# A change to a kernel

A Trainium2 kernel in Tile. Each change is traced through the code before it is run; then its result is given, and at the end why.

## The inputs

From the reference program:

~~~python
kernel_name = 'mk_metaformer_d2_conv_nchw128_0a6681'
~~~

The reference program's inputs, by name, type and shape:

~~~text
x: float32 [2, 128, 64, 64]
L0_conv_b1_offw: float32 [2, 128, 1, 1]
L0_conv_b1_offb: float32 [2]
L0_conv_b1_modw: float32 [1, 128, 1, 1]
L0_conv_b1_modb: float32 [1]
L0_conv_b1_regw: float32 [256, 128, 1, 1]
L0_conv_b1_gng: float32 [256]
L0_conv_b1_gnb: float32 [256]
L0_conv_b2_offw: float32 [2, 128, 1, 1]
L0_conv_b2_offb: float32 [2]
L0_conv_b2_modw: float32 [1, 128, 1, 1]
L0_conv_b2_modb: float32 [1]
L0_conv_b2_regw: float32 [256, 128, 1, 1]
L0_conv_b2_gng: float32 [256]
L0_conv_b2_gnb: float32 [256]
L0_conv_b3_offw: float32 [18, 128, 3, 3]
L0_conv_b3_offb: float32 [18]
L0_conv_b3_modw: float32 [9, 128, 3, 3]
L0_conv_b3_modb: float32 [9]
L0_conv_b3_regw: float32 [256, 128, 3, 3]
L0_conv_b3_gng: float32 [256]
L0_conv_b3_gnb: float32 [256]
L0_conv_b4_offw: float32 [98, 128, 7, 7]
L0_conv_b4_offb: float32 [98]
L0_conv_b4_modw: float32 [49, 128, 7, 7]
L0_conv_b4_modb: float32 [49]
L0_conv_b4_regw: float32 [256, 128, 7, 7]
L0_conv_b4_gng: float32 [256]
L0_conv_b4_gnb: float32 [256]
L0_conv_pool_w: float32 [256, 128, 1, 1]
L0_conv_pool_gng: float32 [256]
L0_conv_pool_gnb: float32 [256]
L0_conv_fuse_w: float32 [128, 1280, 1, 1]
L0_conv_fuse_gng: float32 [128]
L0_conv_fuse_gnb: float32 [128]
L0_ffn_router_w: float32 [128, 8]
L0_ffn_router_b: float32 [8]
L0_ffn_expert_w: float32 [8, 128, 128]
L0_ffn_expert_b: float32 [8, 128]
L1_conv_in_proj_w: float32 [512, 128]
L1_conv_dwconv_w: float32 [512, 1, 5, 5]
L1_conv_conv1d_w: float32 [256, 1, 4]
L1_conv_conv1d_b: float32 [256]
L1_conv_x_proj_w: float32 [40, 256]
L1_conv_dt_proj_w: float32 [256, 8]
L1_conv_dt_proj_b: float32 [256]
L1_conv_A_log: float32 [256, 16]
L1_conv_D: float32 [256]
L1_conv_out_proj_w: float32 [128, 256]
L1_conv_ca_fc1_w: float32 [16, 256]
L1_conv_ca_fc2_w: float32 [256, 16]
L1_conv_sa_conv_w: float32 [1, 2, 7]
L1_ffn_gate_w: float32 [64, 128]
L1_ffn_gate_b: float32 [64]
L1_ffn_weight1: float32 [64, 129, 512]
L1_ffn_weight2: float32 [64, 513, 128]
~~~

## The kernel

This version passes the check below. Parts that the changes do not touch are left out, as marked.

~~~python
# ... lines 1 to 6 stand in the diff
from concourse._compat import with_exitstack
F32 = mybir.dt.float32
I32 = mybir.dt.int32
AF = mybir.ActivationFunctionType
ALU = mybir.AluOpType
AX = mybir.AxisListType
PSUM = bass.MemoryType.PSUM
ET = mybir.EngineType
DRAM = bass.MemoryType.DRAM
P = 128
B = 2
C = 128
H = W = 64
N = H * W
NT = N // P
GT = 4
# ... lines 23 to 25 left out
NG = NT // GT
BRANCH = [(1, 0), (1, 0), (3, 1), (7, 3)]
TAPS = [(j, ky, kx, p) for j, (k, p) in enumerate(BRANCH) for ky in range(k) for kx in range(k)]
NTAP = len(TAPS)
# ... lines 30 to 32 left out
TW = H + 3
# ... lines 34 to 37 left out
LC = 512
# ... lines 39 to 44 left out
    (0.48989460429305826, -0.507486399893158, 0.7424575539234817),
    (0.5868072547341634, 0.09425357983670994, 0.991116262687965),
    (0.7107812553701236, 0.7469326608428299, 0.44209160016625004),
]
class Env:
    def __init__(self, tc, ctx, d):
        self.tc, self.nc, self.d = tc, tc.nc, d
        cp = ctx.enter_context(tc.tile_pool(name="const", bufs=1))
        nc = self.nc
# ... lines 54 to 62 stand in the diff
    nc.vector.tensor_scalar(out, var, eps, None, ALU.add)
    nc.scalar.activation(out, out, AF.Sqrt)
    yield
    yield
    nc.vector.reciprocal(out, out)
def token_norm_gen(env, pool, tag, src, dst, eps):
    nc = env.nc
    st = pool.tile([P, GT, 6], F32, name=tag + "_st", tag=tag + "_st")
    mv = pool.tile([P, GT, 2], F32, name=tag + "_mv", tag=tag + "_mv")
    rs = pool.tile([P, GT], F32, name=tag + "_rs", tag=tag + "_rs")
    for j in range(GT):
        nc.vector.bn_stats(st[:, j, :], src[:, j, :])
        nc.vector.bn_aggr(mv[:, j, :], st[:, j, :])
    yield from rstd_gen(nc, rs, mv[:, :, 1], eps)
    for j in range(GT):
        nc.vector.tensor_scalar(
            dst[:, j, :], src[:, j, :], mv[:, j, 0:1], rs[:, j : j + 1], ALU.subtract, ALU.mult
        )
    yield
def token_norm(*args):
    for _ in token_norm_gen(*args):
        pass
def transpose4(nc, ident, ps, srcs):
    for j, s in enumerate(srcs):
        nc.tensor.transpose(ps[:, j, :], s, ident)
def group_coefs_gen(env, pool, pp, mv, gamma, beta, gm, k, eps, tag):
    nc = env.nc
    new = lambda t: pool.tile([P, k], F32, name=f"{tag}_{t}", tag=f"{tag}_{t}")
# ... lines 91 to 94 left out
    for _ in range(4):
# ... lines 96 to 101 left out
    for _ in range(4):
        yield
    nc.vector.tensor_copy(v, ps[:, 1, :])
    yield from rstd_gen(nc, v, v, eps)
# ... lines 106 to 110 left out
class Side:
    def __init__(self):
        self.todo = deque()
    def add(self, *gens):
        self.todo.extend(gens)
    def step(self):
        while self.todo:
            try:
                next(self.todo[0])
                return
            except StopIteration:
                self.todo.popleft()
    def drain(self):
        while self.todo:
            self.step()
def mixed(gens, n):
    todo, live = deque(gens), deque()
    while todo or live:
        if todo and len(live) < n:
            live.append(todo.popleft())
        gen = live.popleft()
        try:
            next(gen)
            live.append(gen)
            yield
        except StopIteration:
            pass
def together(gens, n):
    for _ in mixed(gens, n):
        pass
class L0Conv:
    def __init__(self, env, ctx, x1):
        tc, nc, d = env.tc, env.nc, env.d
        self.env, self.x1 = env, x1
        pool = lambda name, bufs, **kw: ctx.enter_context(tc.tile_pool(name=name, bufs=bufs, **kw))
        wp = pool("l0w", 1)
        self.dp = pool("l0d", 1, space=DRAM)
        self.gn = wp.tile([P, 2, 10], F32, name="gn")
        self.gnf = wp.tile([P, 2], F32, name="gnf")
        self.stats = [wp.tile([P, 8, NG, 6], F32, name=f"stats{b}") for b in range(B)]
        self.xm = [wp.tile([P, 1], F32, name=f"xm{b}") for b in range(B)]
        self.table = [self.dp.tile([TW * TW, 4 * C], F32, name=f"table{b}", tag=f"table{b}") for b in range(B)]
        self.yd = [self.dp.tile([8, P, N], F32, name=f"yd{b}", tag=f"yd{b}") for b in range(B)]
        self.xp = [self.dp.tile([P, H + 6, W + 6], F32, name=f"xp{b}", tag=f"xp{b}") for b in range(B)]
        self.fd = [self.dp.tile([P, N], F32, name=f"fd{b}", tag=f"fd{b}") for b in range(B)]
        dram = lambda name, shape, dt: self.dp.tile(shape, dt, name=name, tag=name)
        self.w4d = {(1, g): dram(f"w4d{g}", [P, GT, NTAP, 4], F32) for g in range(NG)}
        self.idxd = {(1, g): dram(f"idxd{g}", [P, GT, NTAP], I32) for g in range(NG)}
        self.normed = set()
    def open_offsets(self, pool):
        wp = pool("l0a", 1)
        self.wcen = wp.tile([P, NO], F32, name="wcen")
        self.wring = wp.tile([P, 8, 174], F32, name="wring")
        self.wout = wp.tile([P, 40, 147], F32, name="wout")
        self.obias = wp.tile([P, NO], F32, name="obias")
        self.base = wp.tile([P, OT, 2 * NTAP], F32, name="base")
        self.ring = wp.tile([P, 7, RS + 1, W], F32, name="ring")
        self.padc = [wp.tile([P, 8, W + 6], F32, name=f"padc{i}") for i in range(2)]
        self.xsum = wp.tile([P, NG], F32, name="xsum")
        self.sp = pool("l0n", 1)
        self.op = pool("l0o", 1)
    def load_weights(self):
        nc, d = self.env.nc, self.env.d
        nc.scalar.dma_start(out=self.wcen, in_=d["wcen"])
        nc.scalar.dma_start(out=self.wring, in_=d["wring"])
        nc.scalar.dma_start(out=self.wout, in_=d["wout"])
        nc.scalar.dma_start(out=self.obias, in_=d["obias"].partition_broadcast(P))
# ... lines 178 to 219 stand in the diff
        nc.scalar.copy(at, pb.rearrange("p j (y x) -> p (j y) x", x=W))
        for dy in range(2):
            for dx in range(2):
                q = 2 * dy + dx
                to = tab[2 - dy : 2 - dy + H, 2 - dx : 2 - dx + W, q * C : (q + 1) * C]
                to = to.rearrange("(t two) x c -> two x t c", two=2)
                for yl in range(2):
                    nc.sync.dma_start(
# ... lines 228 to 235 stand in the diff
        nc = self.env.nc
        xm = self.xm[b]
        nc.vector.tensor_reduce(xm, self.xsum, AX.X, ALU.add)
# ... lines 239 to 250 stand in the diff
                    todo[0] = wait - 1, what
                else:
                    todo.popleft()
# ... lines 254 to 268 stand in the diff
            for k in range(GT):
                mats = self.products(2 * k)
                for i in range(7):
# ... lines 272 to 278 stand in the diff
                if k % OT == 0:
                    raw = self.op.tile([P, OT, NO], F32, name="raw")
                end = None
                if k % OT == OT - 1:
                    o = slice(k - OT + 1, k + 1)
                    store = (b, g, idx, w4) if dst is None and k == GT - 1 else None
                    end = functools.partial(
                        self.corners, g * GT + k - OT + 1, raw, idx[:, o, :], w4[:, o, :, :], store
                    )
# ... lines 288 to 296 stand in the diff
        self.env.nc.sync.dma_start(out=stage[:, :n, :], in_=self.xp[b][:, y0 : y0 + n, :])
        return stage
    def to_ring(self, stage, s, n):
        nc = self.env.nc
        for kx in range(7):
            nc.scalar.copy(self.ring[:, kx, s : s + n, :], stage[:, :n, kx : kx + W])
        if s == 0 and n == 2:
            nc.scalar.copy(self.ring[:, :, RS, :], self.ring[:, :, 0, :])
    def products(self, r0):
        nc = self.env.nc
        self.p_f.rotate(-1)
        po = self.po = self.p_f[0].tile([P, NO], F32, name="po")
# ... lines 309 to 311 left out
        mm = functools.partial
        todo = [mm(nc.tensor.matmul, po, win(3, 3), self.wcen, start=True, stop=False)]
        for i, (ky, kx) in enumerate(RING):
            todo.append(mm(nc.tensor.matmul, po[:, 6:], win(ky, kx), self.wring[:, i, :], start=False, stop=False))
        for i, (ky, kx) in enumerate(OUTER):
            last = i == len(OUTER) - 1
            todo.append(mm(nc.tensor.matmul, po[:, 33:], win(ky, kx), self.wout[:, i, :], start=False, stop=last))
        return todo
    def corners(self, t0, raw, idx, w4, store):
        nc, sp = self.env.nc, self.op
        yxm = sp.tile([P, 3, OT, NTAP], F32, name="yxm")
        for i, (k, _) in enumerate(BRANCH):
# ... lines 324 to 336 left out
        pos = yxm[:, 0:2, :, :].rearrange("p s j t -> p (s j t)")
        nc.vector.tensor_scalar(pos, pos, -2.0, H + 0.5, ALU.max, ALU.min)
# ... lines 339 to 343 left out
        nc.vector.tensor_copy(ii, pos)
        nc.vector.tensor_copy(fl, ii)
        yield
        nc.vector.tensor_tensor(up, fl, pos, ALU.is_gt)
        nc.vector.tensor_tensor(fl, fl, up, ALU.subtract)
        yield
        nc.vector.tensor_tensor(fr, pos, fl, ALU.subtract)
# ... lines 351 to 359 left out
        nc.vector.tensor_scalar(row, fl[:, 0:n], float(TW), float(2 * TW + 2), ALU.mult, ALU.add)
        nc.vector.tensor_tensor(idx.rearrange("p j t -> p (j t)"), row, fl[:, n:], ALU.add)
# ... lines 362 to 368 left out
        if store:
            b, g, idx, w4 = store
            nc.sync.dma_start(out=self.idxd[b, g], in_=idx)
            nc.sync.dma_start(out=self.w4d[b, g], in_=w4)
        yield
    def new_group(self, pool):
        w4 = pool.tile([P, GT, NTAP, 4], F32, name="w4")
        idx = pool.tile([P, GT, NTAP], I32, name="idx")
        return idx, w4
    def load_group(self, b, g):
        nc = self.env.nc
        idx, w4 = self.new_group(self.ip)
        nc.sync.dma_start(out=idx, in_=self.idxd[b, g])
        nc.sync.dma_start(out=w4, in_=self.w4d[b, g])
        return idx, w4
    def run(self, build, after):
        env, tc, nc = self.env, self.env.tc, self.env.nc
        pools = lambda ctx: lambda name, bufs, **kw: ctx.enter_context(tc.tile_pool(name=name, bufs=bufs, **kw))
        with ExitStack() as ctx:
            pool = pools(ctx)
            self.rp, self.regw = pool("l0rw", 1), {}
            self.ip = pool("l0i", 2)
            self.vp = pool("l0v", 6)
            self.stp = pool("l0s", 2)
            self.pending = []
            first = ctx.enter_context(ExitStack())
# ... lines 395 to 425 stand in the diff
            ahead = {}
            def runs():
                for g in range(1, NG):
                    ahead[g] = self.new_group(self.ip)
                    yield 0, g, ahead[g]
                    yield 1, g - 1, None
                yield 1, NG - 1, None
            conv.add(self.offset_stream(runs()))
            for g in range(NG):
                self.sample(0, g, *cur, conv, rest, 2 if g else 3)
                cur = ahead.get(g + 1)
            conv.drain()
            rest.drain()
            psum.close()
            first.close()
            side = ctx.enter_context(tc.tile_pool(name="l0ps", bufs=2, space=PSUM))
            rest.add(after(0, side))
            cur = self.load_group(1, 0)
            for g in range(NG):
                nxt = self.load_group(1, g + 1) if g + 1 < NG else None
                self.sample(1, g, *cur, conv, rest, 2)
                cur = nxt
            for f in self.late:
                f()
            for _, f in self.pending:
                f()
            self.pending = []
# ... lines 453 to 473 stand in the diff
                nc.vector.tensor_tensor(up, up, w, ALU.mult)
                for j in range(0, GT, 2):
                    two = slice(j, j + 2)
                    low = self.p_r.tile([P, 2, 2, C], F32, name="low")
                    w = pw[:, two, tw, 2:4].unsqueeze(3).to_broadcast([P, 2, 2, C])
                    nc.vector.tensor_tensor(low, v4[:, two, 2:4, :], w, ALU.mult)
                    nc.vector.tensor_tensor(up[:, two], up[:, two], low, ALU.add)
                pt = self.p_t.tile([P, GT, P], F32, name="pst")
# ... lines 482 to 493 left out
                self.late.append(functools.partial(self.product, b, g, br, t, st))
                if len(self.late) > 2:
                    self.late.popleft()()
                due = [f for n, f in self.pending if n == 0]
                self.pending = [(n - 1, f) for n, f in self.pending if n]
                for f in due:
                    f()
                conv.step()
                for _ in range(pace):
                    rest.step()
    def product(self, b, g, br, t, st):
# ... lines 505 to 507 left out
        if first:
            self.out = [self.p_o.tile([P, 512], F32, name="out") for _ in range(2)]
# ... lines 510 to 518 left out
        if t % CH == CH - 1 and c in (0, 1, 3, 4) and not (b == B - 1 and g == NG - 1 and c > 2):
            self.pending.append((4, functools.partial(self.load_chunk, c + 3 if c < 3 else c - 3)))
        if last:
            for half in range(2):
# ... lines 523 to 526 left out
                self.pending.append((4, functools.partial(nc.vector.bn_stats, self.stats[b][:, r, g, :], ys)))
    def finish(self, b, fp, sp, pp, cs):
        env, nc, d = self.env, self.env.nc, self.env.d
        x1, stats, xm = self.x1[b], self.stats[b], self.xm[b]
        ps = lambda shape, name: pp.tile(shape, F32, name=name, tag="m")
        fw = fp.tile([P, 10, C], F32, name="fw")
        pw = fp.tile([P, 256], F32, name="pwl")
        nc.sync.dma_start(out=fw, in_=d["fuse_w"])
        nc.sync.dma_start(out=pw, in_=d["pool_w"])
        mv = fp.tile([P, 10, 2], F32, name="mv")
        while self.made[b] < NG * NTAP or self.pending:
# ... lines 538 to 544 left out
        for half in range(2):
            nc.tensor.matmul(px[:, half : half + 1], pw[:, half * P : (half + 1) * P], xm, start=True, stop=True)
        nc.vector.tensor_copy(mv[:, 8:10, 0], px)
        yield
        coefs = group_coefs_gen(env, fp, pp, mv, self.gn[:, 0, :], self.gn[:, 1, :], env.gm16, 10, 1e-5, "ga")
        sc, sh = yield from coefs
# ... lines 551 to 561 left out
        nk = N // cs
# ... lines 563 to 570 left out
        for _ in range(3):
            yield
        held = deque()
        for g in range(nk):
            cut = slice(g * cs, (g + 1) * cs)
            yc = ycs.pop(g)
# ... lines 577 to 593 left out
        for _ in range(2):
# ... lines 595 to 601 left out
        def residual(g):
            cut = slice(g * 512, (g + 1) * 512)
            xc = sp.tile([P, 512], F32, name="xr", bufs=2)
# ... lines 605 to 615 left out
        yield from mixed([residual(g) for g in range(NG)], 2)
class L0Ffn:
    def __init__(self, env, dp, wp, gp):
        nc, d = env.nc, env.d
        self.env, self.dp, self.gp = env, dp, gp
# ... lines 621 to 630 left out
    def group(self, b, g, x1, x2, sp, pp):
        env, nc = self.env, self.env.nc
# ... lines 633 to 635 left out
        xc = sp.tile([P, GT, P], F32, name="xc")
# ... lines 637 to 642 left out
        for _ in range(2 + more):
            yield
        xn = sp.tile([P, GT, C], F32, name="xn")
        yield from token_norm_gen(env, sp, "n1", xt, xn, 1e-5)
        pb = bank([P, GT, P], "pb")
        transpose4(nc, env.ident, pb, [xn[:, j, :] for j in range(GT)])
# ... lines 649 to 654 left out
        for _ in range(2 + more):
# ... lines 656 to 658 left out
        nc.vector.tensor_tensor(lg, pl, self.rb.unsqueeze(1).to_broadcast([P, GT, E0]), ALU.add)
        s1 = sp.tile([P, GT], F32, name="s1")
        nc.vector.tensor_reduce(s1, lg, AX.X, ALU.max)
        nc.vector.tensor_tensor(lg, lg, s1.unsqueeze(2).to_broadcast([P, GT, E0]), ALU.subtract)
# ... lines 663 to 667 left out
        nc.vector.tensor_tensor(lg, lg, s1.unsqueeze(2).to_broadcast([P, GT, E0]), ALU.mult)
        mine = lg.unsqueeze(3).to_broadcast(big)
        other = lg.unsqueeze(2).to_broadcast(big)
# ... lines 671 to 675 left out
        nc.vector.tensor_tensor(eq, eq, self.tri.unsqueeze(1).to_broadcast(big), ALU.mult)
# ... lines 677 to 684 left out
        nc.vector.tensor_tensor(gate, gate, s1.unsqueeze(2).to_broadcast([P, GT, E0]), ALU.mult)
# ... lines 686 to 691 left out
        gd = self.dp.tile([E0, 512], F32, name=f"gd{b}_{g}", tag=f"gd{b}_{g}")
# ... lines 693 to 695 left out
        for _ in range(3 + 4 * more):
            yield
        flat = xnt.rearrange("p j t -> p (j t)").unsqueeze(1)
        h = E0 - self.gp
        if self.gp:
            nc.gpsimd.tensor_tensor(gb[:, h:, :], gb[:, h:, :], flat.to_broadcast([P, E0 - h, 512]), ALU.mult)
        for e in range(0, h, 2):
            nc.vector.tensor_tensor(
                gb[:, e : e + 2, :], gb[:, e : e + 2, :], flat.to_broadcast([P, 2, 512]), ALU.mult
            )
            yield
        po = bank([P, GT, C], "po")
        for j in range(GT):
            cut = slice(j * P, (j + 1) * P)
            for e in range(E0):
                nc.tensor.matmul(
                    po[:, j, :], gb[:, e, cut], self.ew[:, e * C : (e + 1) * C], start=e == 0, stop=False
# ... lines 713 to 716 left out
        for _ in range(1 + 2 * more):
# ... lines 718 to 721 left out
PH, PW = 8, 6
KP = (PH + 4) * (PW + 4)
NI, NJ = H // PH, (W + PW - 1) // PW
# ... lines 725 to 730 left out
def view(ap, offset, dims):
    return bass.AP(ap.tensor, ap.offset + offset, [list(ap.ap[0])] + [list(x) for x in dims])
def position_matrices(env, pos):
    nc, w = env.nc, env.d["dwconv_w"]
    n = KP * NPOS * CG
    flat = pos.rearrange("o p s c -> o p (s c)")
    for o in range(512 // CG):
        for at in range(0, NPOS * CG, 512):
            nc.sync.dma_start(out=flat[o, :, at : at + 512], in_=env.zero[:KP, :512])
            if at % 1024:
                yield
    for t in range(25):
        dy, dx = divmod(t, 5)
        for o in range(512 // CG):
            to = bass.AP(
                pos.tensor,
                pos.offset + o * n + (dy * (PW + 4) + dx) * NPOS * CG,
                [[((PW + 4) * NPOS + PW) * CG, PH], [(NPOS + 1) * CG, PW], [1, CG]],
            )
            src = w[t : t + 1, o * CG : (o + 1) * CG].unsqueeze(1).to_broadcast([1, PW, CG])
            nc.sync.dma_start(out=to, in_=src.to_broadcast([PH, PW, CG]))
            yield
class L1Conv:
    def __init__(self, env, dp, wp, x2, x3):
# ... lines 755 to 765 stand in the diff
        self.dtb = load("dt_proj_b", [P, 2])
        self.A = load("A_log", [P, 2, DS])
        self.D = load("D", [P, 2])
# ... lines 769 to 774 stand in the diff
        nc.scalar.activation(self.A, self.A, AF.Exp)
        nc.vector.tensor_scalar(self.A, self.A, -1.0, None, ALU.mult)
        self.xsd = [self.dp.tile([256, 3 + N], F32, name=f"xsd{b}", tag=f"xsd{b}") for b in range(B)]
        self.zsd = [self.dp.tile([256, N], F32, name=f"zsd{b}", tag=f"zsd{b}") for b in range(B)]
        self.att = [self.dp.tile([2, N + 6], F32, name=f"att{b}", tag=f"att{b}") for b in range(B)]
        self.sad = [self.dp.tile([1, N], F32, name=f"sad{b}", tag=f"sad{b}") for b in range(B)]
# ... lines 781 to 790 stand in the diff
        held = deque()
        def later(*todo):
            held.append(todo)
            if len(held) > 2:
                for f in held.popleft():
                    f()
        def last():
            while held:
# ... lines 799 to 802 left out
        copy = lambda out, in_: functools.partial(nc.scalar.copy, out, in_)
        ipw = sp.tile([P, 512], F32, name="ipw", bufs=1)
        nc.sync.dma_start(out=ipw, in_=d["in_proj_w"])
        hs = sp.tile([P, NJ, H + 4, PW + 4], F32, name="hs", bufs=1)
# ... lines 807 to 811 left out
        yield from mixed([self.norm(b, g, hs, sp, bank) for g in range(NG)], 2)
        yg = CG if b == 0 else 2 * CG
        zst = sp.tile([NPATCH, 2, 256 // yg, NPOS], F32, name="zst", bufs=1)
        for o in range(512 // CG):
# ... lines 816 to 819 left out
            nc.sync.dma_start(out=tm, in_=self.pos[o])
# ... lines 821 to 830 left out
            yield from last()
# ... lines 832 to 839 left out
            yield from last()
# ... lines 841 to 843 left out
            for py in range(PH):
                img = sp.tile([yg, NI, W], F32, name="img", tag="io", bufs=3)
                at = (o + 1) * CG % 256 or 256
                ch = slice(at - yg, at)
                dst = self.xsd[b][ch, 3:] if x_half else self.zsd[b][ch, :]
                dst = dst.rearrange("c (i y x) -> c y i x", y=PH, x=W)[:, py, :, :]
                for x0, nx in ((0, 4), (4, 2)):
# ... lines 851 to 853 left out
                    nj = NJ if x0 + nx <= W - PW * (NJ - 1) else NJ - 1
                    to = view(img, x0, [(W, NI), (PW, nj), (1, nx)])
                    todo = [copy(to, ps.rearrange("p x (i j) -> p i j x", j=NJ)[:, :, 0:nj, :])]
                    if x0:
                        todo.append(functools.partial(nc.sync.dma_start, out=dst, in_=img))
                    later(*todo)
                    if x0 or b == B - 1:
                        yield
            yield from last()
# ... lines 863 to 867 left out
            if o == 3:
                st = sp.tile([P, 2, 2, NG], F32, name="st8", bufs=1)
                yield from mixed([self.channel_stats(b, h, g, st, sp) for h in range(2) for g in range(NG)], 2)
                yield from self.channel_attention(b, st, sp, bank)
        yield from self.position_attention(b, zst, sp, bank)
    def norm(self, b, g, hs, sp, bank):
        env, nc = self.env, self.env.nc
        hn = sp.tile([P, GT, C], F32, name="hn", tag="io", bufs=3)
# ... lines 876 to 878 left out
        yield from token_norm_gen(env, sp, "n2", hn, hn, 1e-6)
# ... lines 880 to 883 left out
        pb = pb.rearrange("p j (y x) -> p (j y) x", x=W)
        rows = slice(2 + 8 * g, 10 + 8 * g)
        nc.scalar.copy(
            hs[:, 1:NJ, rows, 0:PW].rearrange("p j y x -> p y j x"),
            pb[:, :, 4:W].rearrange("p y (j x) -> p y j x", x=PW),
        )
        nc.scalar.copy(hs[:, 0, rows, 2:PW], pb[:, :, 0:4])
        nc.scalar.copy(hs[:, 0 : NJ - 1, rows, PW : PW + 4], hs[:, 1:NJ, rows, 0:4])
        yield
    def channel_stats(self, b, half, g, st, sp):
        nc = self.env.nc
        xs = sp.tile([P, 512], F32, name="xst", tag="io", bufs=3)
        nc.sync.dma_start(out=xs, in_=self.xsd[b][half * P : (half + 1) * P, 3 + g * 512 : 3 + (g + 1) * 512])
        for _ in range(3):
            yield
        nc.vector.tensor_reduce(st[:, half, 0, g : g + 1], xs, AX.X, ALU.add)
        nc.vector.tensor_reduce(st[:, half, 1, g : g + 1], xs, AX.X, ALU.max)
# ... lines 901 to 925 left out
    def position_attention(self, b, zst, sp, bank):
# ... lines 927 to 932 left out
        att = self.att[b]
# ... lines 934 to 944 left out
        yield from mixed([self.position_weights(b, g, sp, bank) for g in range(NG)], 3)
    def position_weights(self, b, g, sp, bank):
        nc, att = self.env.nc, self.att[b]
# ... lines 948 to 961 left out
    def prepare(self, b, k, sp, pp, res):
        env, nc = self.env, self.env.nc
# ... lines 964 to 966 left out
        xc = sp.tile([P, 2, LC + 3], F32, name="xc", bufs=1)
# ... lines 968 to 979 left out
        xs = sp.tile([P, 2, LC], F32, name="xs", bufs=1)
# ... lines 981 to 1036 left out
        for i, (sc, _, add) in enumerate(SQUARES):
# ... lines 1038 to 1052 left out
        res.update(xs=xs, zz=zz, dl=dl, du=du)
    def scan(self, sp, ps, pp, rest, ahead):
        env, nc = self.env, self.env.nc
# ... lines 1056 to 1066 left out
        for _ in gen:
# ... lines 1068 to 1088 left out
        adds, py = deque(), {}
        def add(k, half, by, what, first, last):
            if first:
                py[k, half] = ps.tile([P, LC], F32, name=f"py{half}", tag=f"py{half}", bufs=1)
            nc.tensor.matmul(py[k, half], by, what, start=first, stop=last)
# ... lines 1094 to 1100 left out
        side, keep = Side(), None
        for u, (k, n, half) in enumerate(units):
# ... lines 1103 to 1117 left out
            if last:
                side.drain()
# ... lines 1120 to 1138 left out
        for _ in project(B * NK - 1):
# ... lines 1140 to 1165 left out
    def run(self, after, ahead):
        tc = self.env.tc
        with (
            tc.tile_pool(name="scs", bufs=2) as sp,
            tc.tile_pool(name="scp", bufs=2, space=PSUM) as ps,
            tc.tile_pool(name="scm", bufs=3, space=PSUM) as pp,
        ):
            self.dtw = sp.tile([8, 256], F32, name="dtw", bufs=1)
            self.ow = sp.tile([P, 2, P], F32, name="ow", bufs=1)
            self.env.nc.sync.dma_start(out=self.dtw, in_=self.env.d["dt_proj_w"])
            self.env.nc.sync.dma_start(out=self.ow, in_=self.env.d["out_proj_w"])
            rest = Side()
            rest.add(after(pp))
            self.scan(sp, ps, pp, rest, ahead)
EC = 4
EQ = 16
NHC = HID // P
EARLY = 9
LATE = 4
class L1Ffn:
    def __init__(self, env, ctx):
        self.env, self.ctx = env, ctx
        self.early, self.w1 = None, []
# ... lines 1189 to 1192 left out
        self.env.nc.sync.dma_start(out=w1, in_=src)
        self.w1.append(w1)
    def ahead(self):
        if self.early is None:
            self.early = self.ctx.enter_context(self.env.tc.tile_pool(name="f1x", bufs=EARLY, side="right"))
        if len(self.w1) < EARLY:
            self.fetch(self.early)
    def run(self, x3, out):
        tc, nc, d = self.env.tc, self.env.nc, self.env.d
        env = self.env
        with ExitStack() as ctx:
            wp = ctx.enter_context(tc.tile_pool(name="f1w", bufs=1))
            late = ctx.enter_context(tc.tile_pool(name="f1y", bufs=LATE))
            G = wp.tile([P, N], F32, name="G")
            s1 = wp.tile([P, 1], F32, name="s1")
            w2b = wp.tile([P, C], F32, name="w2b")
            for b in range(B):
                nc.scalar.dma_start(out=w2b[b * E1 : (b + 1) * E1, :], in_=d["weight2"][:, HID, :])
            pq = ctx.enter_context(tc.tile_pool(name="f1q", bufs=1, space=PSUM))
            pd = [pq.tile([P, E1], F32, name=f"pd{b}") for b in range(B)]
            self.gate(x3, G, s1, pd, late)
            hp = ctx.enter_context(tc.tile_pool(name="f1h", bufs=1))
            ob = [hp.tile([P, P], F32, name=f"ob{b}") for b in range(B)]
            ip = ctx.enter_context(tc.tile_pool(name="f1i", bufs=6))
            x3t = {}
            work = [(b, g) for b in range(B) for g in range(NG)]
            def load(i):
                if i < len(work):
                    b, g = work[i]
                    x3t[i] = ip.tile([P, GT, C], F32, name="x3t")
                    nc.sync.dma_start(out=x3t[i], in_=x3[b][:, g * GT : (g + 1) * GT, :])
            self.experts(hp, pd, ob, w2b, late, lambda: [load(i) for i in range(5)])
            with (
                tc.tile_pool(name="f1o", bufs=3) as sp,
                tc.tile_pool(name="f1op", bufs=4, space=PSUM) as pp,
            ):
                for i, (b, g) in enumerate(work):
                    load(i + 5)
                    x = x3t.pop(i)
                    px = pp.tile([P, GT, P], F32, name="px")
                    flat = px.rearrange("p j t -> p (j t)")
                    nc.tensor.matmul(flat, ob[b], G[:, g * 512 : (g + 1) * 512], start=True, stop=False)
                    for j in range(GT):
                        nc.tensor.matmul(px[:, j, :], x[:, j, :], env.ident, start=False, stop=j == GT - 1)
                    so = sp.tile([P, 512], F32, name="so")
                    nc.vector.tensor_copy(so, flat)
                    nc.sync.dma_start(out=out[b, :, g * 512 : (g + 1) * 512], in_=so)
    def gate(self, x3, G, s1, pd, late):
        env, tc, nc, d = self.env, self.env.tc, self.env.nc, self.env.d
        with (
            tc.tile_pool(name="f1r", bufs=1) as rp,
            tc.tile_pool(name="f1s", bufs=2) as sp,
            tc.tile_pool(name="f1p", bufs=2, space=PSUM) as pp,
        ):
            xn = [rp.tile([P, NT, C], F32, name=f"xn{b}") for b in range(B)]
# ... lines 1248 to 1283 left out
            for g in range(NG):
# ... lines 1285 to 1290 left out
                for j in range(GT):
                    t = g * GT + j
                    for b in range(B):
                        nc.tensor.matmul(
                            pd[b], xn[b][:, t, :], gt[:, j, b * E1 : (b + 1) * E1], start=t == 0, stop=t == NT - 1
                        )
    def experts(self, hp, pd, ob, w2b, late, then):
        env, tc, nc, d = self.env, self.env.tc, self.env.nc, self.env.d
        K = E1 // EQ
        R = P // EQ
# ... lines 1301 to 1304 left out
        for q in range(K):
            nc.scalar.dma_start(
                out=w1b[:, q, :],
                in_=d["weight1"][q * EQ : (q + 1) * EQ, C, :].unsqueeze(1).to_broadcast([EQ, R, HID]),
# ... lines 1309 to 1311 left out
        for q in range(K):
            for c in range(NHC):
                to = view(pick, (q * NHC + c) * P + q * EQ, [(E1, B), (1, EQ)])
                nc.gpsimd.tensor_copy(to, view(env.ident, c * B, [(1, B), (R, EQ)]))
        for q in range(K):
            for b in range(B):
                to = view(own, q * EQ * P + b, [(P + R, EQ)])
                nc.vector.tensor_copy(to, pd[b][:, q * EQ : (q + 1) * EQ])
        with (
            tc.tile_pool(name="f1b", bufs=2) as bp,
            tc.tile_pool(name="f1hp", bufs=2, space=PSUM) as pp,
            tc.tile_pool(name="f1op1", bufs=1, space=PSUM) as po,
        ):
            w2 = {}
            def load(c):
                pool = self.early if c < EARLY else late
                w2[c] = pool.tile([P, EC, NHC, C], F32, name="wt")
                src = d["weight2"][c * EC : (c + 1) * EC, 0:HID, :].rearrange("e (p h) o -> p e h o", h=NHC)
                nc.sync.dma_start(out=w2[c], in_=src)
            for c in range(EARLY + LATE, E1 // EC):
                self.fetch(self.early if c % 2 else late)
            for q in range(K):
# ... lines 1334 to 1345 left out
                to = view(own, q * EQ * P, [(P + R, EQ), (B, NHC), (1, B)])
                nc.vector.tensor_copy(to, view(pt, 0, [(R, EQ), (P, NHC), (1, B)]))
# ... lines 1348 to 1351 left out
            for q in range(K):
                ph = pp.tile([P, NHC, C], F32, name="ph")
# ... lines 1354 to 1362 left out
                os = bp.tile([P, NHC, C], F32, name="os")
# ... lines 1364 to 1373 left out
def metaformer_kernel(ctx: ExitStack, tc: tile.TileContext, d: dict, out: bass.AP):
    env = Env(tc, ctx, d)
    dp = ctx.enter_context(tc.tile_pool(name="x", bufs=1, space=DRAM))
    tile_d = lambda shape, name: [dp.tile(shape, F32, name=f"{name}{b}", tag=f"{name}{b}") for b in range(B)]
    x1 = tile_d([P, N], "x1_")
    x2, x3 = tile_d([P, NT, C], "x2_"), tile_d([P, NT, C], "x3_")
    keep = ctx.enter_context(tc.tile_pool(name="keep", bufs=1))
    last = L1Ffn(env, ctx)
    with tc.manual_schedule(engines={ET.PE, ET.DVE, ET.Activation, ET.Pool, ET.SP}), ExitStack() as l0:
        mixer = L1Conv(env, dp, keep, x2, x3)
        def after(b, pp):
            first = b == 0
            with tc.tile_pool(name=f"fin{b}", bufs=1) as sp:
                yield from conv.finish(b, sp, sp, pp, 256)
            with tc.tile_pool(name=f"f0w{b}", bufs=1) as wp, tc.tile_pool(name=f"f0s{b}", bufs=2) as sp:
                ffn = L0Ffn(env, dp, wp, 0 if first else E0 // 2)
                yield from mixed([ffn.group(b, g, x1[b], x2[b], sp, pp) for g in range(NG)], 2)
# ... lines 1391 to 1397 stand in the diff
    import numpy as np
    a = {k: np.asarray(v) for k, v in i.items()}
    d = {"x": a["x"].reshape(B, C, N)}
    wmat, bias = [], []
    for j, (k, _) in enumerate(BRANCH):
        ow, ob = a[f"L0_conv_b{j + 1}_offw"], a[f"L0_conv_b{j + 1}_offb"]
        w = np.concatenate([ow[0::2], ow[1::2], a[f"L0_conv_b{j + 1}_modw"]], 0)
        wmat.append(w.transpose(1, 2, 3, 0))
# ... lines 1406 to 1411 left out
    d["regw"] = np.concatenate(
        [a[f"L0_conv_b{j + 1}_regw"].reshape(256, C, k * k).transpose(1, 2, 0) for j, (k, _) in enumerate(BRANCH)], 1
# ... lines 1414 to 1416 left out
    d["gn"] = np.stack(
        [np.concatenate([halves(a[f"L0_conv_{n}_{s}"]) for n in names], 1) for s in ("gng", "gnb")], 1
    )
    d["gnf"] = np.stack([a["L0_conv_fuse_gng"], a["L0_conv_fuse_gnb"]], 1)
    d["fuse_w"] = a["L0_conv_fuse_w"].reshape(C, 10, P).transpose(2, 1, 0)
    d["pool_w"] = a["L0_conv_pool_w"].reshape(256, C).T
    d["router_w"] = a["L0_ffn_router_w"]
    d["router_b"] = a["L0_ffn_router_b"]
    d["expert_w"] = a["L0_ffn_expert_w"].transpose(1, 0, 2).reshape(C, E0 * C)
    d["expert_b"] = a["L0_ffn_expert_b"].reshape(1, E0 * C)
    rows = lambda v: v.reshape(2, P, -1).transpose(1, 0, 2)
    d["in_proj_w"] = a["L1_conv_in_proj_w"].T
    d["dwconv_w"] = a["L1_conv_dwconv_w"].reshape(512, 25).T
    d["conv1d_w"] = rows(a["L1_conv_conv1d_w"])
    d["conv1d_b"] = halves(a["L1_conv_conv1d_b"])
    d["x_proj_w"] = rows(a["L1_conv_x_proj_w"].T)
    d["dt_proj_w"] = a["L1_conv_dt_proj_w"].T
    d["dt_proj_b"] = halves(a["L1_conv_dt_proj_b"])
    d["A_log"] = rows(a["L1_conv_A_log"])
    d["D"] = halves(a["L1_conv_D"])
    d["out_proj_w"] = rows(a["L1_conv_out_proj_w"].T)
    d["ca_fc1_w"] = rows(a["L1_conv_ca_fc1_w"].T)
# ... lines 1439 to 1447 left out
        same = part[:, None] // n == part[None, :] // n
        d[f"c_gm{n}"] = same.astype(np.float32) / n
    base = np.empty((P, OT, 2, NTAP), np.float32)
    for t, (_, ky, kx, pad) in enumerate(TAPS):
        base[:, :, 0, t] = 2 * np.arange(OT)[None, :] + (part // W)[:, None] + ky - pad
        base[:, :, 1, t] = (part % W)[:, None] + kx - pad
# ... lines 1454 to 1456 left out
def kernel(**inputs):
    import concourse.bacc as _bacc
    import concourse.tile as _tile
    from concourse import mybir as _mybir
    from concourse.bass_utils import run_bass_kernel_spmd as _run
# ... lines 1462 to 1467 left out
    out = nc.dram_tensor("out_dram", (B, C, N), F32, kind="ExternalOutput").ap()
# ... lines 1469 to 1471 left out
    return r.results[0]["out_dram"].reshape(B, C, H, W)
~~~

## The check

Each version is built for the chip and then run in the instruction-level simulator with its race detector on. The run must end, and the outputs must be finite and agree with the reference within bounds. A version can fail by a data race, a semaphore race, a deadlock, NaN or inf, wrong values, a read of memory that it has not written, or a refusal by the build. The simulator fills memory that was never written with NaN and refuses most reads of bytes that still belong to an earlier tile. Tile gives a tile its slot at its first write; tiles of one tag take their slots in the order in which the code first writes them, while other ready work may be reordered; a deadlock over slots is found when the kernel is built. The race detector takes semaphore waits and drains, with what follows from them, as order. Queue order serves between TensorE's matmuls and transposes, except in the row-tile case below; on another engine it does not order a compute instruction's write after an earlier compute instruction's read, whatever the distance. It also counts as data races, when nothing orders them, two engines on one PSUM bank and 32-partition quadrant, reads included; two matmuls from different row tiles of one tiling mode into one bank and quadrant; and two Pool instructions in which different Q7 cores both read or both write the same 16 partitions, the cores being counted from each operand's start partition. A wait on an engine's compute instruction covers its earlier compute instructions. Most reads of SBUF or PSUM bytes last written under another tensor's name are refused, padding included.

## Change 1, to the kernel above

~~~diff
--- before.py
+++ after.py
@@ -1,6 +1,7 @@
 import functools
 from collections import deque
 from contextlib import ExitStack
+from itertools import chain
 import concourse.bass as bass
 import concourse.tile as tile
 from concourse import mybir
@@ -54,9 +55,9 @@
         self.ident = cp.tile([P, P], F32, name="ident")
         nc.sync.dma_start(out=self.ident, in_=d["c_ident"])
         self.gm16 = cp.tile([P, P], F32, name="gm16")
-        nc.sync.dma_start(out=self.gm16, in_=d["c_gm16"])
+        nc.scalar.dma_start(out=self.gm16, in_=d["c_gm16"])
         self.gm8 = cp.tile([P, P], F32, name="gm8")
-        nc.sync.dma_start(out=self.gm8, in_=d["c_gm8"])
+        nc.scalar.dma_start(out=self.gm8, in_=d["c_gm8"])
         self.zero = cp.tile([P, 512], F32, name="zero")
         nc.vector.memset(self.zero, 0.0)
 def rstd_gen(nc, out, var, eps):
@@ -178,42 +179,44 @@
         nc.scalar.dma_start(out=self.base, in_=d["c_base"])
         nc.scalar.dma_start(out=self.gn, in_=d["gn"])
         nc.scalar.dma_start(out=self.gnf, in_=d["gnf"])
-        for c in range(3):
-            self.load_chunk(c)
-        self.load_chunk(5)
     def load_chunk(self, c):
         self.regw[c] = self.rp.tile([P, CH, 256], F32, name=f"regw{c % 3 if c < 5 else 5}")
         self.env.nc.sync.dma_start(out=self.regw[c], in_=self.env.d["regw"][:, c * CH : (c + 1) * CH, :])
     def zero_table(self, b):
         nc, z = self.env.nc, self.env.zero
-        t = self.table[b]
-        rows = t.rearrange("(y x) e -> y x e", x=TW)
-        for y in (0, 1, TW - 2, TW - 1):
-            nc.sync.dma_start(out=rows[y], in_=z[:TW, :512])
-        for x in (0, 1, TW - 2, TW - 1):
-            nc.sync.dma_start(out=rows[2 : TW - 2, x, :], in_=z[: TW - 4, :])
+        flat = self.table[b].rearrange("r e -> (r e)")
+        n = TW * 4 * C // P
+        for y in (0, TW - 2):
+            to = flat[y * P * n : (y + 2) * P * n].rearrange("(t p n) -> p t n", t=2, p=P)
+            nc.sync.dma_start(out=to, in_=z[:, :n].unsqueeze(1).to_broadcast([P, 2, n]))
+        yield
+        to = bass.AP(flat.tensor, flat.offset + (2 * TW - 2) * 4 * C, [[TW * 4 * C, H], [4 * C, 4], [1, 4 * C]])
+        nc.sync.dma_start(out=to, in_=z[:H, :].unsqueeze(1).to_broadcast([H, 4, 4 * C]))
+        yield
         for y in (0, 3 + H):
             nc.sync.dma_start(
                 out=self.xp[b][:, y : y + 3, :], in_=z[:, : 3 * (W + 6)].rearrange("p (y x) -> p y x", y=3)
             )
     def norm(self, b, pp, tag):
-        for g in range(NG):
-            yield from self.norm_group(b, g, self.sp, pp, tag)
+        yield from self.zero_table(b)
+        yield from mixed([self.norm_group(b, g, self.sp, pp, tag, slack=2) for g in range(NG)], 2)
         yield from self.norm_end(b)
-    def norm_group(self, b, g, sp, pp, tag):
+    def norm_group(self, b, g, sp, pp, tag, xc=None, slack=0):
         env, nc = self.env, self.env.nc
         tab = self.table[b].rearrange("(y x) e -> y x e", x=TW)
         xp = self.xp[b]
-        xc = sp.tile([P, 512], F32, name="xc")
-        nc.sync.dma_start(out=xc, in_=env.d["x"][b, :, g * 512 : (g + 1) * 512])
-        yield
+        if xc is None:
+            xc = sp.tile([P, 512], F32, name=f"xc{g % 2}")
+            nc.sync.dma_start(out=xc, in_=env.d["x"][b, :, g * 512 : (g + 1) * 512])
+            for _ in range(1 + slack):
+                yield
         pt = pp.tile([P, GT, P], F32, name="nrm_pt", tag=tag)
         transpose4(nc, env.ident, pt, [xc[:, j * P : (j + 1) * P] for j in range(GT)])
-        xn = sp.tile([P, GT, C], F32, name="xn")
+        xn = sp.tile([P, GT, C], F32, name=f"xn{g % 2}" if slack else "xn")
         nc.scalar.copy(xn, pt)
-        yield
-        yield
-        yield from token_norm_gen(env, sp, "n0", xn, xn, 1e-6)
+        for _ in range(2 + slack):
+            yield
+        yield from token_norm_gen(env, sp, f"n0{g % 2}" if slack else "n0", xn, xn, 1e-6)
         pb = pp.tile([P, GT, P], F32, name="pad_pt", tag=tag)
         transpose4(nc, env.ident, pb, [xn[:, j, :] for j in range(GT)])
         at = self.padc[g % 2][:, :, 3 : 3 + W]
@@ -228,8 +231,8 @@
                         out=to[yl][:, g * GT : (g + 1) * GT, :], in_=xn[yl * W : (yl + 1) * W, :, :]
                     )
         nc.scalar.dma_start(out=xp[:, 3 + 8 * g : 11 + 8 * g, :], in_=self.padc[g % 2])
-        yield
-        yield
+        for _ in range(2 + slack):
+            yield
         nc.vector.tensor_reduce(self.xsum[:, g : g + 1], at, AX.XY, ALU.add)
         yield
     def norm_end(self, b):
@@ -239,12 +242,12 @@
         nc.vector.tensor_scalar(xm, xm, 1.0 / N, None, ALU.mult)
         self.normed.add(b)
         yield
-    def offset_stream(self, runs):
+    def offset_stream(self, runs, ahead=None):
         nc = self.env.nc
-        chain = iter(())
+        arith = iter(())
         todo = deque()
         def piece():
-            nonlocal chain
+            nonlocal arith
             if todo:
                 wait, what = todo[0]
                 if wait:
@@ -254,15 +257,16 @@
                     k, po, raw, end = what
                     nc.vector.tensor_tensor(raw[:, k % OT, :], po, self.obias, ALU.add)
                     if end:
-                        yield from chain
-                        chain = end()
-            next(chain, None)
+                        yield from arith
+                        arith = end()
+            next(arith, None)
             yield
         for b, g, dst in runs:
-            assert b in self.normed
+            while not (ahead or b in self.normed):
+                yield from piece()
             idx, w4 = dst or self.new_group(self.op)
             yb = 8 * g
-            stage = self.rows(b, yb, 8)
+            stage = ahead or self.rows(b, yb, 8)
             yield from piece()
             self.to_ring(stage, 0, 8)
             yield from piece()
@@ -272,7 +276,7 @@
                     for m in mats[7 * i : 7 * i + 7]:
                         m()
                     if k + 1 < GT and i == 1:
-                        stage = self.rows(b, yb + 2 * k + 8, 2)
+                        stage = ahead[:, 2 * k + 8 :] if ahead else self.rows(b, yb + 2 * k + 8, 2)
                     if k + 1 < GT and i == 4:
                         self.to_ring(stage, (2 * k + 8) % RS, 2)
                     yield from piece()
@@ -288,9 +292,10 @@
                 todo.append((5 if len(self.p_f) > 1 else 0, (k, self.po, raw, end)))
                 if len(self.p_f) == 1:
                     yield from piece()
+            ahead = None
         while todo:
             yield from piece()
-        for _ in chain:
+        for _ in arith:
             yield
     def rows(self, b, y0, n):
         stage = self.sp.tile([P, 8, W + 6], F32, name="stage", bufs=1)
@@ -395,31 +400,52 @@
             self.open_offsets(pools(first))
             for i in range(2):
                 nc.vector.memset(self.padc[i], 0.0)
-            self.zero_table(0)
+            psum = ctx.enter_context(ExitStack())
+            right = lambda name: pools(psum)(name, 1, space=PSUM, side="right")
+            self.p_f = deque([right("l0po")])
+            cur = self.new_group(self.ip)
             with (
                 tc.tile_pool(name="nrm", bufs=3) as sp,
                 tc.tile_pool(name="nrmp", bufs=4, space=PSUM) as pp,
             ):
-                together([self.norm_group(0, g, sp, pp, "nrm") for g in range(NG)], 3)
-            self.load_weights()
-            self.zero_table(1)
-            for _ in self.norm_end(0):
-                pass
+                xs = []
+                for g in range(NG):
+                    if g % GT == 0:
+                        x = self.vp.tile([P, GT, 4 * C], F32, name="v")
+                    xs.append(x[:, g % GT, :])
+                    nc.sync.dma_start(out=xs[g], in_=env.d["x"][0, :, g * 512 : (g + 1) * 512])
+                self.load_weights()
+                for _ in self.zero_table(0):
+                    pass
+                norms = [self.norm_group(0, g, sp, pp, "nrm", x) for g, x in enumerate(xs)]
+                together(norms[:2], 2)
+                stage = sp.tile([P, 14, W + 6], F32, name="stage0", bufs=1)
+                nc.sync.dma_start(out=stage, in_=self.xp[0][:, 0:14, :])
+                others = Side()
+                others.add(mixed(norms[2:], 3))
+                for _ in range(24):
+                    others.step()
+                offsets = self.offset_stream([(0, 0, cur)], stage)
+                while others.todo:
+                    next(offsets)
+                    for _ in range(3):
+                        others.step()
+                self.load_chunk(0)
+                for _ in self.norm_end(0):
+                    pass
+                for _ in offsets:
+                    pass
             self.p_w = pool("l0pw", 1, space=PSUM)
             self.p_r = pool("l0pr", 1, space=PSUM)
             self.p_t = pool("l0pt", 2, space=PSUM)
             self.p_o = pool("l0py", 2, space=PSUM)
-            psum = ctx.enter_context(ExitStack())
-            self.p_f = deque([pools(psum)("l0po", 1, space=PSUM)])
+            self.pending = [(n, functools.partial(self.load_chunk, c)) for n, c in ((1, 1), (10, 2), (30, 5))]
             early = psum.enter_context(ExitStack())
-            p_m = pools(early)("l0pm", 1, space=PSUM)
+            p_m = pools(early)("l0pm", 1, space=PSUM, side="right")
             def more():
                 early.close()
-                self.p_f.append(pools(psum)("l0po2", 1, space=PSUM))
+                self.p_f.append(right("l0po2"))
                 yield
-            cur = self.new_group(self.ip)
-            for _ in self.offset_stream([(0, 0, cur)]):
-                pass
             conv, rest = Side(), Side()
             self.late, self.made = deque(), [0, 0]
             rest.add(self.norm(1, p_m, "misc"), more(), build)
@@ -453,21 +479,31 @@
             rest.drain()
     def sample(self, b, g, idx, w4, conv, rest, pace):
         env, nc = self.env, self.env.nc
-        pw = None
+        pw, vs = None, {}
+        def gather(v, t, tiles):
+            for j in tiles:
+                nc.gpsimd.indirect_dma_start(
+                    out=v[:, j, :],
+                    out_offset=None,
+                    in_=self.table[b],
+                    in_offset=bass.IndirectOffsetOnAxis(ap=idx[:, j, t : t + 1], axis=0),
+                )
         for br, (k, _) in enumerate(BRANCH):
             for t in range(FIRST[br], FIRST[br] + k * k):
                 tw = t % HT
                 if tw == 0:
                     pw = self.p_w.tile([P, GT, HT, 4], F32, name="pw")
                     nc.vector.tensor_copy(pw, w4[:, :, t : t + HT, :])
-                v = self.vp.tile([P, GT, 4 * C], F32, name="v")
-                for j in range(GT):
-                    nc.gpsimd.indirect_dma_start(
-                        out=v[:, j, :],
-                        out_offset=None,
-                        in_=self.table[b],
-                        in_offset=bass.IndirectOffsetOnAxis(ap=idx[:, j, t : t + 1], axis=0),
-                    )
+                if b == 0 and g == 0 and t == 0:
+                    for i in range(6):
+                        vs[i] = self.vp.tile([P, GT, 4 * C], F32, name="v")
+                        gather(vs[i], i, range(0, 2))
+                if t in vs:
+                    v = vs.pop(t)
+                    gather(v, t, range(2, GT))
+                else:
+                    v = self.vp.tile([P, GT, 4 * C], F32, name="v")
+                    gather(v, t, range(GT))
                 v4 = v.rearrange("p j (q c) -> p j q c", q=4)
                 up = v4[:, :, 0:2, :]
                 w = pw[:, :, tw, 0:2].unsqueeze(3).to_broadcast([P, GT, 2, C])
@@ -755,11 +791,13 @@
         nc, d = env.nc, env.d
         self.env, self.dp, self.x2, self.x3 = env, dp, x2, x3
         self.pos = dp.tile([512 // CG, KP, NPOS, CG], F32, name="pos")
+        self.wp = wp
+    def constants(self):
+        nc, d, wp = self.env.nc, self.env.d, self.wp
         def load(name, shape, src=None):
             t = wp.tile(shape, F32, name="w_" + name)
             nc.sync.dma_start(out=t, in_=d[name] if src is None else src)
             return t
-        self.wp = wp
         self.c1w = load("conv1d_w", [P, 2, 4])
         self.c1b = load("conv1d_b", [P, 2])
         self.xpw = load("x_proj_w", [P, 2, 40])
@@ -769,6 +807,7 @@
         self.fc1 = load("ca_fc1_w", [P, 2, 16])
         self.fc2 = load("ca_fc2_w", [16, 256])
         self.saw = load("sa_conv_w", [14, 1])
+        yield
         self.sqb = wp.tile([P, len(SQUARES)], F32, name="sqb")
         for i, (_, t, _) in enumerate(SQUARES):
             nc.vector.memset(self.sqb[:, i : i + 1], t)
@@ -781,10 +820,11 @@
         self.w1 = [wp.tile([P, 2, 4], F32, name=f"w1_{b}") for b in range(B)]
         for b in range(B):
             for h in range(2):
-                nc.sync.dma_start(out=self.xsd[b][h * P : (h + 1) * P, 0:3], in_=env.zero[:, 0:3])
+                nc.sync.dma_start(out=self.xsd[b][h * P : (h + 1) * P, 0:3], in_=self.env.zero[:, 0:3])
             for s in range(2):
-                nc.sync.dma_start(out=self.att[b][s : s + 1, 0:3], in_=env.zero[0:1, 0:3])
-                nc.sync.dma_start(out=self.att[b][s : s + 1, N + 3 :], in_=env.zero[0:1, 0:3])
+                nc.sync.dma_start(out=self.att[b][s : s + 1, 0:3], in_=self.env.zero[0:1, 0:3])
+                nc.sync.dma_start(out=self.att[b][s : s + 1, N + 3 :], in_=self.env.zero[0:1, 0:3])
+            yield
     def convs(self, b, sp, pp):
         env, nc, d = self.env, self.env.nc, self.env.d
         bank = lambda shape, name: pp.tile(shape, F32, name=name, tag="m")
@@ -1391,7 +1431,7 @@
             with tc.tile_pool(name=f"cv{b}", bufs=2) as sp:
                 yield from mixer.convs(b, sp, pp)
         conv = L0Conv(env, l0, x1)
-        conv.run(position_matrices(env, mixer.pos), after)
+        conv.run(chain(mixer.constants(), position_matrices(env, mixer.pos)), after)
         mixer.run(functools.partial(after, 1), last.ahead)
     last.run(x3, out)
 def _layout(i):
~~~

### Trace

1. The hunks in order, without judgement.
- Import of `chain`.
- `gm16`/`gm8` loads move to the scalar queue.
- `load_weights` no longer loads chunks of `regw`.
- `zero_table` becomes a generator with three wide DMAs on `table[b]`, then the `xp` rows.
- `norm` runs two groups at once, with parity tags `xc0/1`, `xn0/1`, `n00/n01` in `l0n`.
- `norm_group` may take a ready `xc`.
- `offset_stream` takes `ahead`, and waits instead of asserting.
- `run`: `x` for batch 0 goes into two `v` tiles, `stage0` is `[P,14,70]`, group 0's offsets interleave with the norms, the offset PSUM pools go to `side="right"`, and chunks 1, 2, 5 go to `pending`.
- `sample`: six half gathers at the start.
- `L1Conv` constants move to a generator in `rest`.

2. `zero_table` numbers. A table row is 67·512 = 34304 elements and n = 268, so 128·268 is exactly one row. y = 0 and 65 zero rows 0, 1, 65, 66. The `bass.AP` starts at cell 132 = (1, 65), has 64 rows of step 67 cells, and 4 cells each: (y,65), (y,66), (y+1,0), (y+1,1) for y = 1..64. The last touches (65,0) and (65,1). Columns 0, 1, 65, 66 of rows 2..64 are therefore all covered, in bounds. The source `[64,4,512]` matches.
Does an interior store get erased? Stores such as `tab[2 - dy : 2 - dy + H, ...]` are emitted after the zeroing in both paths, and overlapping writes to one DRAM tile become dependencies, so the interior lands last.

3. Batch 0 norms. `xs[g]` is `x[:, g % GT, :]`, 512 wide; NG = 8 gives two `v` tiles. Each transpose reads a 128-column cut. The generators are lazy, so `zero_table(0)` precedes all of them.
`padc[g % 2]` under `mixed(norms[2:], 3)`: are groups 2 and 4 too close on `padc[0]`? The start order is 2, 2, 3, 2, 4, 3, so group 4 runs two steps behind, after group 2 within a round. Group 2's copy is at step k and its `tensor_reduce(... at ...)` at k+2; group 4's copy comes in that round just after. The reduce is emitted first, so the read belongs to the right data and the later write waits on it. Group 5 starts only when 2 ends, with 3 already at L-1; it is clear.

4. `stage0`. `together(norms[:2], 2)` has written xp rows 3..18, and rows 0..2 are zeroed; rows 0..13 are all written. `ahead[:, 2 * k + 8 :]` gives rows 8, 10, 12 for k = 0, 1, 2 and `to_ring` takes two of them, ending at row 13. The `stage0` tile lives in `nrm`, and `for _ in offsets` ends inside that `with`.
`ahead or ...` tests a tile for truth; no printed line shows it could be false, and a plain object is true.
Weights and `padc` zeros are emitted earlier. Others: 6 groups of 8 steps = 48, minus 24, at 3 per trip is about 8 trips; `next(offsets)` has at least 34, so no StopIteration escapes.

5. PSUM banks. In the norm phase: `nrmp` 4 + `l0po` 1. Afterwards left 1+1+2+2 = 6, right `l0po` and `l0pm`: 8 exactly. `early.close()` frees `l0pm`, the top of the right side, before `right("l0po2")`. `psum.close()` then leaves two banks for `l0ps`. It fits.

6. `norm(1, p_m, "misc")` runs two groups over one bank. Does a tile stay held across a yield? `pt` is filled and copied by `nc.scalar.copy(xn, pt)` in one step; `pb` is filled and copied into `at` in one step. Each use closes before the other group's next tile, so there is no cycle. Group 2 starts only after group 0 ends, so the parity tags `xc0`, `xn0` and `padc[0]` are reused after their last emitted readers.

7. Pace of the offset stream, since the norm is now longer. Per group 3+4+3+4+1 = 15 steps; 8·15 + 2 + 1 = 123 steps. At 3 per tap, `normed` holds after tap 40; it was 73 steps before. Run (0,1) takes 2 + 28 + 4 = 34 conv steps. Run (1,0) then spins until step 42, and takes 42..71; (0,2) takes 72..101. Its last `todo` waits 5 and executes at step 107. Samples 0 and 1 give 120 steps, so `corners` segments up to 14 are emitted before sample 2 reads `idx`.
How many segments are there? Part of `corners` is left out. However, with more than 14 yields, `yield from arith` would add steps to every run, and the earlier stream, starting its (1,0) at step 35, had a margin of only 7 steps over some 13 runs. Its passing implies about 14 or fewer, and the last `yield` follows all stores. Two runs of 30 per 60 taps keep that margin constant. It closes, though narrowly, and by inference.
Could `conv.drain()` spin? No: `normed` is set in sample 0.

8. Chunks of `regw`. `pending` entries 1, 10, 30 fire at taps 1, 10, 30. The indices run to 5 over 60 taps, so CH = 10. Chunk 1 is first used at about tap 12, chunk 2 at 22, chunk 5 at 52. Chunk 0 is loaded before the samples. The tag order of chunk 3 over 0 and 4 over 1 stays as before.

9. Early gathers. Slots: two `x` tiles plus six `vs` on 6 buffers; the `x` readers (transposes) are all emitted before, so the wrap waits on finished work. `gather(vs[i], i, range(0, 2))` and later `gather(v, t, range(2, GT))` together write all four j before `v4` is read. Tap 6 takes tap 0's slot, whose readers are emitted by then. `cur`'s idx is complete, because `offsets` was run out.

10. `constants()`. All names resolve: `wp` and `d` are local, `env.zero` became `self.env.zero`. It precedes `position_matrices` in `chain`, and `rest.drain()` precedes `after(0, side)`, so `xsd`, `att` and `w1` exist before `convs`. The local `chain` was renamed to `arith`, including its `nonlocal`.

11. SBUF. `nrm` loses three `xc` slots (6 KiB) and gains 3920 bytes; `l0n` gains about 4.3 KiB. The net is about 2 KiB; the total cannot be formed, since RS, OT and others are left out.

12. Weighing. No certain fault was found. The riskiest new access is sample 2's read of `ahead[2]`, closed by the count in step 7; next is the `padc[0]` reuse, closed by the round order. Space and the hidden `corners` yields remain as residual risk. The forecast is a pass.

Verdict before the run: it passes the check (chance of passing: 77 in 100).

### Result

The version passed the check. It also gave the right result on a Trainium2 chip.

## Why change 1 passed

A near version deadlocked:

~~~text
DeadlockException: Deadlock detected!
Tile xn_1045 (needed by I-1046, InstTensorCopy from kernel.py::216) is waiting for a slot of tag 'xn' (without tag= or offset=, a tile's tag is its name) of pool 'l0n' (bufs=1); all of that tag's slots are held by xn_995.
Tile v_1438 (needed by I-1441, InstDMACopy from kernel.py::485) is waiting for a slot of tag 'v' (without tag= or offset=, a tile's tag is its name) of pool 'l0v' (bufs=6); all of that tag's slots are held by v_1128, v_1195, v_1257, v_1312, v_1348, v_1394.
[cut]
~~~

From that version to this one:

~~~diff
--- before.py
+++ after.py
@@ -207,5 +207,5 @@
         xp = self.xp[b]
         if xc is None:
-            xc = sp.tile([P, 512], F32, name="xc")
+            xc = sp.tile([P, 512], F32, name=f"xc{g % 2}")
             nc.sync.dma_start(out=xc, in_=env.d["x"][b, :, g * 512 : (g + 1) * 512])
             for _ in range(1 + slack):
@@ -213,9 +213,9 @@
         pt = pp.tile([P, GT, P], F32, name="nrm_pt", tag=tag)
         transpose4(nc, env.ident, pt, [xc[:, j * P : (j + 1) * P] for j in range(GT)])
-        xn = sp.tile([P, GT, C], F32, name="xn")
+        xn = sp.tile([P, GT, C], F32, name=f"xn{g % 2}" if slack else "xn")
         nc.scalar.copy(xn, pt)
         for _ in range(2 + slack):
             yield
-        yield from token_norm_gen(env, sp, "n0", xn, xn, 1e-6)
+        yield from token_norm_gen(env, sp, f"n0{g % 2}" if slack else "n0", xn, xn, 1e-6)
         pb = pp.tile([P, GT, P], F32, name="pad_pt", tag=tag)
         transpose4(nc, env.ident, pb, [xn[:, j, :] for j in range(GT)])
~~~

The easiest place to break is `norm`, which now runs two groups through `self.sp`, the `l0n` pool with `bufs=1`. A group writes `xn` in `nc.scalar.copy(xn, pt)` and still reads it several yields later, in `token_norm_gen` and `transpose4`. `mixed(..., 2)` emits the next group's copy before those reads.

The near version shows the consequence: `xn_1045` waits for the only slot of `'xn'`, held by `xn_995`. With Activation under `tc.manual_schedule`, the holder's `nc.scalar.activation(out, out, AF.Sqrt)` likely stands behind the waiting copy, so the holder's last readers never become ready. The stopped `v_1438` is likely a consequence. The message gives the two waits; the slot rule, first writes of one tag in code order, is the check's own statement.

`name=f"xn{g % 2}" if slack else "xn"` gives each live group its own slot, and the `n0` tags split likewise. Two parities suffice because `mixed` starts group 2 only after group 0 raises StopIteration, so `xn0` is rewritten after its emitted readers. For batch 0 `slack` is 0 and the `nrm` pool has `bufs=3` for at most three live groups.

The trace in hindsight. Step 6 decided it: groups two apart never overlap, so two parities are enough. Step 12 ranked another place as riskiest.

False counts: step 4, "about 8 trips", is 9, since after 24 + 24 steps `others.todo` still holds the generator, which raises StopIteration only on the next call. Step 7, "starting its (1,0) at step 35", is 33 by its own counting: the old `more()` ran at rest step 74, after conv step 25, so passes k = 2 and 3 of run (0,1) took 7 pieces each. The gap to 42 is thus 9, not 7. Step 11, "about 4.3 KiB", is 4256 bytes padded, 4.16 KiB.

Step 7's bound on `corners` segments and step 11's space rested on left-out lines; the pass settles both for this build.

To carry over. When a generator is interleaved with a second copy of itself, compare each tag's buffers with the number of copies live between its first write and its last read, under the emitted engine order.
